# A change to a kernel

A Trainium2 kernel in raw Bass. Each change is traced through the code before it is run; then its result is given, and at the end why.

## The inputs

From the reference program:

~~~python
kernel_name = 'mk_perceiver_d1_seqx_r2_b2b66c'
~~~

The reference program's inputs, by name, type and shape:

~~~text
x: float32 [1, 256, 512]
ctx_1024: float32 [1, 25088, 512]
L0_xattn_Wq: float32 [512, 512]
L0_xattn_Wk: float32 [512, 512]
L0_xattn_Wv: float32 [512, 512]
L0_xattn_Wo: float32 [512, 512]
L0_attn_Wqk: float32 [512, 1024]
L0_attn_bqk: float32 [1024]
L0_attn_Wv: float32 [512, 512]
L0_attn_bv: float32 [512]
L0_attn_Wn: float32 [512, 16]
L0_attn_bn: float32 [16]
L0_attn_Wo: float32 [512, 512]
L0_attn_bo: float32 [512]
L0_ffn_w1_w: float32 [2048, 512]
L0_ffn_w1_s: float32 [2048]
L0_ffn_w2_w: float32 [2048, 512]
L0_ffn_w2_s: float32 [2048]
L0_ffn_h1_w: float32 [2048, 2048]
L0_ffn_h1_s: float32 [2048]
L0_ffn_h2_w: float32 [2048, 2048]
L0_ffn_h2_s: float32 [2048]
L0_ffn_w3_w: float32 [512, 2048]
L0_ffn_w3_s: float32 [512]
~~~

## The kernel

This version passes the check below. Parts that the changes do not touch are left out, as marked.

~~~python
from contextlib import ExitStack
import numpy as np
import concourse.bass as bass
from concourse import mybir
F32 = mybir.dt.float32
F32R = mybir.dt.float32r
BF16 = mybir.dt.bfloat16
ALU = mybir.AluOpType
ACT = mybir.ActivationFunctionType
P = 128
L = 256
E = 512
S = 25088
H = 16
D = E // H
HID = 2048
KE = E // P
KH = HID // P
LT = L // P
HG = P // D
G = H // HG
CH = 512
NC = S // CH
TC = CH // P
EPS = 1e-5
UNIT = KH * P
assert NC * CH == S and G == TC == KE
def f32(ap):
    return ap.bitcast(F32)
def layernorm(nc, dve, x, xn, stats, mv, link, var_ready, sd_ready, times, xn_ready):
# ... lines 31 to 38 left out
    for a in range(LT):
        nc.vector.tensor_scalar(xn[:, a, :], x[:, a, :], mv[:, a, 0:1], mv[:, a, 3:4],
                                ALU.subtract, ALU.mult).then_inc(xn_ready, 1)
class Chain:
    def __init__(self, engine, sem):
        self.engine, self.sem, self.n = engine, sem, 0
    def __call__(self, instruction):
# ... lines 46 to 52 stand in the diff
            return stack.enter_context(nc.sbuf_tensor(name, shape, dt))
        def sem(name):
            return stack.enter_context(nc.semaphore(name))
        wk_hi, wk_lo = sb("wk_hi", [P, KE, E], F32R), sb("wk_lo", [P, KE, E], F32R)
        wv_hi, wv_lo = sb("wv_hi", [P, KE, E], F32R), sb("wv_lo", [P, KE, E], F32R)
        raw = sb("ctx_raw", [P, KE, CH])
        c_hi, c_lo = sb("c_hi", [P, 2, KE, CH], F32R), sb("c_lo", [P, 2, KE, CH], F32R)
        kst = sb("k_stack", [P, 2, HG, G, CH], F32R)
        qst = sb("q_stack", [P, HG, G, L], F32R)
# ... lines 62 to 68 stand in the diff
        x_sb = probs[:, 1, 0, :].rearrange("p (a n) -> p a n", a=LT)
        xn = probs[:, 1, 1, :].rearrange("p (a n) -> p a n", a=LT)
        xnT = v[:, :, :].rearrange("p a n -> p (a n)").rearrange("p (k l) -> p k l", k=KE)
        sc = [stack.enter_context(nc.psum_tensor(f"sc{i}", [P, HG * L], F32)) for i in range(2)]
        kp = stack.enter_context(nc.psum_tensor("kp", [P, CH], F32))
        vp = stack.enter_context(nc.psum_tensor("vp", [P, E], F32))
        acc = stack.enter_context(nc.psum_tensor("acc", [P, G, L], F32))
        x_loaded, wq_loaded, wo_loaded = sem("x_loaded"), sem("wq_loaded"), sem("wox_loaded")
        wk_loaded, wv_loaded, ctx_loaded = sem("wk_loaded"), sem("wv_loaded"), sem("ctx_loaded")
        ident_zero, const_ready, chain = sem("ident_zero"), sem("const_ready"), sem("dve_chain")
        var_ready, sd_ready, xn_ready = sem("var_ready"), sem("sd_ready"), sem("xn_ready")
        xnT_made, xnT_ready, q_made = sem("xnT_made"), sem("xnT_ready"), sem("q_made")
        q_hi, q_lo, q_dup = sem("q_hi"), sem("q_lo"), sem("q_dup")
        wk_hi_done, wv_hi_done = sem("wk_hi_done"), sem("wv_hi_done")
        wk_split, wv_split = sem("wk_split"), sem("wv_split")
        ctx_hi, ctx_split = sem("ctx_hi"), sem("ctx_split")
# ... lines 85 to 90 stand in the diff
        SCALE = float(D) ** -0.5
        def q_of(j):
# ... lines 93 to 105 stand in the diff
        def _(sp):
            sp.dma_start(x_sb, x_rows).then_inc(x_loaded, 16)
            sp.dma_start(wk_raw, wkT).then_inc(wk_loaded, 16)
            sp.dma_start(wq_raw, wqT).then_inc(wq_loaded, 16)
            sp.dma_start(raw[:], ctxT[0]).then_inc(ctx_loaded, 16)
            sp.dma_start(wv_raw, wvT).then_inc(wv_loaded, 16)
            for c in (1, 2):
# ... lines 113 to 124 stand in the diff
            nc.gpsimd.memset(zeros[:], 0.0).then_inc(const_ready, 1)
            pool.wait_ge(ident_zero, 1)
            nc.gpsimd.affine_select(out=ident[:], in_=ident[:], compare_op=ALU.not_equal, fill=1.0,
                                    base=0, pattern=[[-1, P]], channel_multiplier=1).then_inc(const_ready, 1)
            pool.wait_ge(wv_hi_done, 1)
            nc.gpsimd.tensor_tensor(wv_lo[:], wv_raw, f32(wv_hi[:]), ALU.subtract).then_inc(wv_split, 1)
            pool.wait_ge(wv_split, 1)
            for j in range(HG):
                pool.wait_ge(q_hi, j + 1)
                if j:
                    pool.wait_ge(q_dup, j)
                nc.gpsimd.tensor_copy(qst[D:2 * D, j, :, :], qst[0:D, j, :, :]).then_inc(q_dup, 1)
# ... lines 137 to 142 stand in the diff
            nc.scalar.activation(mv[:, :, 2:3], mv[:, :, 2:3], ACT.Sqrt).then_inc(sd_ready, 1)
            def k_rows(u, par, g, source):
                act.wait_ge(k_made, u + 1)
                for j in range(HG):
                    nc.scalar.activation(kst[0:D, par, j, g, :], source[D * j:D * (j + 1), :],
                                         ACT.Copy).then_inc(k_hi, 1)
            def sigmoid(n, tile, t, g, first):
# ... lines 150 to 153 left out
            def rounded(hi, source, loaded, count, done):
                act.wait_ge(loaded, count)
                nc.scalar.activation(hi, source, ACT.Copy).then_inc(done, 1)
            rounded(wk_hi[:], wk_raw, wk_loaded, 16, wk_hi_done)
            rounded(c_hi[:, 0, :, :], raw[:], ctx_loaded, 16, ctx_hi)
            rounded(wv_hi[:], wv_raw, wv_loaded, 16, wv_hi_done)
            act.wait_ge(q_made, 1)
            for j in range(HG):
                nc.scalar.activation(qst[0:D, j, :, :], q_of(j), ACT.Copy, scale=SCALE).then_inc(q_hi, 1)
            for g in range(G):
# ... lines 164 to 170 stand in the diff
                        sigmoid(tile * G + g, tile, t, g, first)
                    if k_next:
                        k_rows(tile + TC, 1 - par, t, kp[:])
                    for g in (2, 3):
                        sigmoid(tile * G + g, tile, t, g, first)
            chunks(act, one)
        @block.vector
        def _(dve):
# ... lines 179 to 181 left out
            def split_chunk(c, par):
                dve.wait_ge(ctx_loaded, 16 * c + 16)
                nc.vector.tensor_copy(c_hi[:, par, :, :], raw[:]).then_inc(ctx_hi, 1)
                dve.wait_ge(ctx_hi, c + 1)
                nc.vector.tensor_tensor(c_lo[:, par, :, :], raw[:], f32(c_hi[:, par, :, :]),
                                        ALU.subtract).then_inc(ctx_split, 1)
            def k_rest(u, par, g, source):
                for j in range(HG):
                    dve.wait_ge(k_hi, u * HG + j + 1)
                    nc.vector.tensor_tensor(kst[D:2 * D, par, j, g, :], source[D * j:D * (j + 1), :],
                                            f32(kst[0:D, par, j, g, :]), ALU.subtract).then_inc(k_lo, 1)
                nc.vector.tensor_copy(kst[2 * D:3 * D, par, :, g, :],
                                      kst[0:D, par, :, g, :]).then_inc(k_dup, 1)
# ... lines 195 to 202 left out
            nc.vector.tensor_tensor(wk_lo[:], wk_raw, f32(wk_hi[:]), ALU.subtract).then_inc(wk_split, 1)
            dve.wait_ge(ctx_hi, 1)
            nc.vector.tensor_tensor(c_lo[:, 0, :, :], raw[:], f32(c_hi[:, 0, :, :]), ALU.subtract).then_inc(ctx_split, 1)
            for j in range(HG):
                dve.wait_ge(q_hi, j + 1)
                nc.vector.scalar_tensor_tensor(out=qst[2 * D:3 * D, j, :, :], in0=q_of(j), scalar=SCALE,
                                               in1=f32(qst[0:D, j, :, :]), op0=ALU.mult,
                                               op1=ALU.subtract).then_inc(q_lo, 1)
# ... lines 211 to 217 stand in the diff
                        dve.wait_ge(v_made, tile + 1)
                        split_chunk(c + 2, par)
                    if k_next:
                        k_rest(tile + TC, 1 - par, t, kp[:])
                    if k_next or t < TC - 1:
                        v_out(tile + 1, (t + 1) % 2, not (first and t == 0))
            chunks(dve, one)
            dve.wait_ge(probs_used, NC * TC)
            for g in range(G):
                nc.vector.tensor_copy(oT[:, g, :], acc[:, g, :]).then_inc(o_saved, 1)
            dve.wait_ge(x_loaded, 32)
            for a, projected in enumerate((kp, vp)):
                dve.wait_ge(o_projected, a + 1)
                nc.vector.tensor_tensor(x1[:, a, :], x1[:, a, :], projected[:], ALU.add).then_inc(x1_ready, 1)
            dve.wait_ge(x1_ready, LT)
        @block.tensor
        def _(pe):
# ... lines 235 to 238 left out
            for a in range(LT):
                pe.wait_ge(xn_ready, a + 1)
                for k in range(KE):
                    last = nc.tensor.transpose(sc[1][:, k * L + a * P:k * L + (a + 1) * P],
# ... lines 243 to 246 left out
            for g in range(G):
                for k in range(KE):
                    last = nc.tensor.matmul(sc[0][:, g * L:(g + 1) * L], wq_raw[:, k, g * P:(g + 1) * P],
                                            xnT[:, k, :], start=k == 0, stop=k == KE - 1)
            last.then_inc(q_made, 1)
            def k_project(u, par, g, to, free):
# ... lines 253 to 255 left out
                for w, c in ((wk_hi, c_hi), (wk_lo, c_hi), (wk_hi, c_lo)):
                    for k in range(KE):
                        last = nc.tensor.matmul(to, w[:, k, g * P:(g + 1) * P], c[:, par, k, :],
# ... lines 259 to 261 left out
            def v_project(m, par, t, free):
# ... lines 263 to 265 left out
                for c, w in ((c_hi, wv_hi), (c_hi, wv_lo), (c_lo, wv_hi)):
                    for k in range(KE):
                        last = nc.tensor.matmul(vp[:], c[:, par, k, t * P:(t + 1) * P], w[:, k, :],
# ... lines 269 to 271 left out
            def scores(n, par, t, g, free):
                if free:
                    pe.wait_ge(probs_ready, n - 1)
                for j in range(HG):
                    last = nc.tensor.matmul(sc[g % 2][:, j * L:(j + 1) * L],
                                            kst[0:3 * D, par, j, g, t * P:(t + 1) * P],
                                            qst[0:3 * D, j, g, :], start=True, stop=True)
                last.then_inc(scores_ready, 1)
            def weigh(tile, t):
                pe.wait_ge(v_ready, tile + 1)
                for g in range(G):
                    pe.wait_ge(probs_ready, tile * G + g + 1)
                    for j in range(HG):
                        h = g * HG + j
                        last = nc.tensor.matmul(acc[D * j:D * (j + 1), g, :], v[:, t % 2, h * D:(h + 1) * D],
                                                probs[:, t % 2, g, j * L:(j + 1) * L], start=False, stop=False,
                                                skip_group_check=True)
                last.then_inc(probs_used, 1)
            pe.wait_ge(wk_split, 1)
            pe.wait_ge(ctx_split, 1)
            for g in range(G):
                k_project(g, 0, g, k_first[g], False)
            pe.wait_ge(wv_split, 1)
            pe.wait_ge(k_lo, 2 * HG)
# ... lines 296 to 302 stand in the diff
                    pe.wait_ge(ctx_split, c + 2)
                for t in range(TC):
                    tile = c * TC + t
                    for g in (0, 1):
                        scores(tile * G + g, par, t, g, not (first and t == 0))
                    if k_next:
                        k_project(tile + TC, 1 - par, t, kp[:], True)
                    for g in (2, 3):
                        scores(tile * G + g, par, t, g, True)
                    if k_next or t < TC - 1:
                        ahead = t + 1 if t < TC - 1 else 0
                        v_project(tile + 1, par if ahead else 1 - par, ahead, True)
                    weigh(tile, t)
            chunks(pe, one)
            pe.wait_ge(wo_loaded, 16)
            for a, to in enumerate((kp, vp)):
                for g in range(G):
                    pe.wait_ge(o_saved, g + 1)
# ... lines 321 to 327 stand in the diff
    SW = L + P
    with ExitStack() as stack:
        def sb(name, shape, dt=F32):
            return stack.enter_context(nc.sbuf_tensor(name, shape, dt))
        def sem(name):
            return stack.enter_context(nc.semaphore(name))
        wqk_sb, wv_sb, wo_sb = sb("wqk_sb", [P, KE, 2 * E]), sb("wvs_sb", [P, KE, E]), sb("wos_sb", [P, KE, E])
        wn_sb, bqk_sb = sb("wn_sb", [P, KE, H]), sb("bqk_sb", [P, 2 * KE])
        bv_sb, bo_sb, bn_sb, bn_neg = sb("bv_sb", [P, E]), sb("bo_sb", [P, E]), sb("bn_sb", [H, 1]), sb("bn_neg", [H, 1])
# ... lines 337 to 342 stand in the diff
        st_p = stack.enter_context(nc.psum_tensor("st_p", [P, HG, 512], F32))
        cx_p = xT_psum[:, :, :].rearrange("p a n -> p (a n)").rearrange("p (g l) -> p g l", g=G)
        v_p, rows_p = st_p[:, 0:LT, :], st_p[:, LT:2 * LT, :].rearrange("p b n -> p (b n)").rearrange("p (g l) -> p g l", g=G)
        n_p = qk_p[1][0:H, 0, :]
        wqk_loaded, wv_loaded, bias_loaded, wo_loaded = (
            sem(n) for n in ("wqk_ld", "wvs_ld", "bias_ld", "wos_ld"))
        mask_one, heads_one, heads_step, const_ready = (
            sem("mask_one"), sem("heads_one"), sem("heads_step"), sem("const2_ready"))
        chain, var_ready, sd_ready, xn_ready = sem("chain2"), sem("var2"), sem("sd2"), sem("xn2_ready")
        xT_made, xT_ready, v_made, v_ready = sem("xT_made"), sem("xT_ready"), sem("vs_made"), sem("vs_ready")
        n_made, bn_ready, n_ready, rows_made, rows_ready = (
# ... lines 354 to 359 stand in the diff
        def _(sp):
            sp.dma_start(wv_sb[:], wv).then_inc(wv_loaded, 16)
            sp.dma_start(wn_sb[:], wn).then_inc(bias_loaded, 16)
            sp.dma_start(bqk_sb[:], bqk).then_inc(bias_loaded, 16)
            sp.dma_start(bn_sb[:], bn).then_inc(bias_loaded, 16)
            sp.dma_start(bv_sb[:], bv.partition_broadcast(P)).then_inc(bias_loaded, 16)
            sp.dma_start(bo_sb[:], bo.partition_broadcast(P)).then_inc(bias_loaded, 16)
# ... lines 367 to 375 stand in the diff
            nc.gpsimd.affine_select(out=heads[:], in_=heads[:], compare_op=ALU.is_ge, fill=0.0, base=0,
                                    pattern=[[P, G], [1, P]], channel_multiplier=-D).then_inc(heads_step, 1)
            pool.wait_ge(heads_step, 1)
            nc.gpsimd.affine_select(out=heads[:], in_=heads[:], compare_op=ALU.is_ge, fill=0.0, base=D - 1,
                                    pattern=[[-P, G], [-1, P]], channel_multiplier=D).then_inc(const_ready, 1)
            pool.wait_ge(mask_one, 1)
            for at in (0, L):
# ... lines 383 to 386 left out
        def _(act):
# ... lines 388 to 397 left out
            for q in range(AHEAD):
                act.wait_ge(raw_loaded[q], 16)
# ... lines 400 to 403 left out
        def _(dve):
# ... lines 405 to 412 left out
            for a in range(LT):
                nc.vector.tensor_tensor(x1[:, a, :], x1[:, a, :], bo_sb[:], ALU.add).then_inc(x1b_ready, 1)
            for a in range(LT):
                dve.wait_ge(v_made, a + 1)
                nc.vector.tensor_tensor(v[:, a, :], v_p[:, a, :], bv_sb[:], ALU.add).then_inc(v_ready, 1)
# ... lines 418 to 421 left out
            def masked(g):
                dve.wait_ge(st_made, g + 1)
                nc.vector.tensor_tensor(st[:, g * HG:(g + 1) * HG, :], st_p[:, :, 0:SW],
                                        mask[:].unsqueeze(1).to_broadcast([P, HG, SW]), ALU.mult).then_inc(st_ready, 1)
# ... lines 426 to 428 left out
            def w_rest(q):
                dve.wait_ge(w_rounded, q + 1)
                nc.vector.tensor_tensor(w_lo[:, q, :], raw[:, q, :], f32(w_hi[:, q, :]),
                                        ALU.subtract).then_inc(w_split, 1)
            keys(0)
            dve.wait_ge(rows_made, 1)
            nc.vector.tensor_copy(n_rows[:], rows_p).then_inc(rows_ready, 1)
            dve.wait_ge(rows_ready, 1)
            keys(1)
# ... lines 438 to 443 stand in the diff
            w_rest(0)
            masked(3)
            w_rest(1)
            dve.wait_ge(cx_made, 2)
            weighed(0)
            weighed(1)
            dve.wait_ge(cx_made, G)
            weighed(2)
            weighed(3)
            dve.wait_ge(x1b_ready, LT)
            for a in range(LT):
# ... lines 455 to 460 stand in the diff
        def _(pe):
            def transposed(done):
                for a in range(LT):
                    pe.wait_ge(xn_ready, done + a + 1)
                    for k in range(KE):
                        last = nc.tensor.transpose(xT_psum[:, a, k * P:(k + 1) * P],
                                                   xn[:, a, k * P:(k + 1) * P], ident[:])
                    last.then_inc(xT_made, 1)
            transposed(0)
            pe.wait_ge(wv_loaded, 16)
            for a in range(LT):
                pe.wait_ge(xT_ready, a + 1)
                for k in range(KE):
                    last = nc.tensor.matmul(v_p[:, a, :], xnT[:, k, a * P:(a + 1) * P], wv_sb[:, k, :],
                                            start=k == 0, stop=k == KE - 1)
                last.then_inc(v_made, 1)
            pe.wait_ge(bias_loaded, 16 * 5)
            for k in range(KE):
                last = nc.tensor.matmul(n_p, wn_sb[:, k, :], xnT[:, k, :], start=k == 0, stop=k == KE - 1)
            last.then_inc(n_made, 1)
            pe.wait_ge(wqk_loaded, 16)
            def queries_keys(g):
# ... lines 483 to 487 left out
                for b in range(2):
                    for k in range(KE):
                        last = nc.tensor.matmul(qk_p[g % 2][:, b, :], wqk_sb[:, k, b * E + g * P:b * E + (g + 1) * P],
                                                xnT[:, k, :], start=k == 0, stop=k == KE - 1)
                last.then_inc(qk_made, 1)
            def scores(g):
# ... lines 494 to 500 left out
                for j in range(HG):
                    rows = slice(D * j, D * (j + 1))
                    nc.tensor.matmul(st_p[:, j, 0:L], kT[rows, g, 0:P], qT[rows, g, :], start=True, stop=True)
                    last = nc.tensor.matmul(st_p[:, j, L:SW], kT[rows, g, P:L], qT[rows, g, P:L],
                                            start=True, stop=True)
                last.then_inc(st_made, 1)
            def weigh(g):
                pe.wait_ge(st_ready, g + 1)
                for s in range(LT):
                    for j in range(HG):
                        h = g * HG + j
                        last = nc.tensor.matmul(cx_p[D * j:D * (j + 1), g, s * P:L], v[:, s, h * D:(h + 1) * D],
                                                st[:, h, s * L:s * L + L - s * P], start=s == 0, stop=s == LT - 1)
                last.then_inc(cx_made, 1)
# ... lines 515 to 517 left out
            for g in range(G):
                last = nc.tensor.matmul(rows_p[:, g, :], heads[:, g, :], n_inv[:], start=True, stop=True)
            last.then_inc(rows_made, 1)
            queries_keys(1)
            scores(0)
            queries_keys(2)
            scores(1)
            weigh(0)
            queries_keys(3)
            scores(2)
            weigh(1)
# ... lines 529 to 534 stand in the diff
            for g in range(G):
                pe.wait_ge(cx_ready, g + 1)
                for a in range(LT):
                    last = nc.tensor.matmul(qk_p[a][:], cT[:, g, a * P:(a + 1) * P], wo_sb[:, g, :],
                                            start=g == 0, stop=g == G - 1)
                    if g == G - 1:
                        last.then_inc(out_made, 1)
            transposed(LT)
U1 = 2 * HID // (2 * 2 * P)
UH = KH
# ... lines 545 to 550 stand in the diff
def units(engine, one):
    for i in range(U1 // RING):
        for q in range(RING):
            one(1, i, q)
    for layer in (2, 3):
        with engine.Fori(0, UH // RING) as i:
            for q in range(RING):
# ... lines 558 to 564 stand in the diff
        def sb(name, shape, dt=F32):
            return stack.enter_context(nc.sbuf_tensor(name, shape, dt))
        def sem(name):
            return stack.enter_context(nc.semaphore(name))
        h_hi = [sb(f"h_hi{i}", [P, KH, L], F32R) for i in range(2)]
        h_lo = [sb(f"h_lo{i}", [P, KH, L], F32R) for i in range(2)]
        hf, gate = sb("hf", [P, 2, L]), sb("gate", [P, 2, L])
        scale = sb("scales", [P, 4, KH])
        s3_sb, y = sb("s3_sb", [P, E]), sb("y", [P, LT, E])
        ps = [stack.enter_context(nc.psum_tensor(f"ps{i}", [P, 2, L], F32)) for i in range(4)]
        py = [stack.enter_context(nc.psum_tensor(f"py{i}", [P, E], F32)) for i in range(LT)]
        scales_loaded, stored = sem("scales_ld"), sem("stored")
        sums_ready, act_ready, hf_ready = sem("sums_ready"), sem("act_ready"), sem("hf_ready")
        h_rounded, h_ready = sem("h_rounded"), sem("h_ready")
        x_rounded, x_split, y_step, y_ready = sem("x_rounded"), sem("x_split"), sem("y_step"), sem("y_ready")
        block = stack.enter_context(nc.Block())
        @block.sync
        def _(sp):
            for i, s in enumerate(scales):
                sp.dma_start(scale[:, i, :], s).then_inc(scales_loaded, 16)
            sp.dma_start(s3_sb[:], s3.partition_broadcast(P)).then_inc(scales_loaded, 16)
# ... lines 586 to 594 stand in the diff
            sp.wait_ge(stored, 16)
        @block.scalar
        def _(act):
            act.wait_ge(scales_loaded, 16 * 5)
            def w_round(layer, i, q):
                at = (q + AHEAD) % RING
                act.wait_ge(raw_loaded[at], i * 16 + 16 * (FIRST[layer] // RING + (q + AHEAD) // RING + 1))
                u = i * RING + (FIRST[layer] + q + AHEAD)
                if layer == 1 and u >= RING:
                    act.wait_ge(sums_ready, 2 * (u - RING + 1))
                elif layer > 1:
                    act.wait_ge(sums_ready, u + (U1 - RING + 1))
                nc.scalar.activation(w_hi[:, at, :], raw[:, at, :], ACT.Copy).then_inc(w_rounded, 1)
            def one(layer, i, q):
                if not (layer == 4 and q + AHEAD >= U3):
                    w_round(layer, i, q)
                if layer == 1:
                    for n in (2 * (i * RING + q), 2 * (i * RING + q) + 1):
                        act.wait_ge(sums_ready, n + 1)
                        if n >= 2:
                            act.wait_ge(hf_ready, n - 1)
                        nc.scalar.activation(gate[:, n % 2, :], ps[n % 4][:, 0, :], ACT.Silu,
                                             scale=scale[:, 0, n:n + 1]).then_inc(act_ready, 1)
                elif layer < 4:
                    n = i * RING + (TILE0[layer] + q)
                    act.wait_ge(sums_ready, n + 1)
                    act.wait_ge(h_ready, n - 1)
                    nc.scalar.activation(hf[:, q % 2, :], ps[q][:, 0, :], ACT.Gelu,
                                         scale=scale[:, layer, bass.ds(i * RING + q, 1)]).then_inc(act_ready, 1)
            units(act, one)
        @block.vector
        def _(dve):
# ... lines 627 to 643 left out
            def one(layer, i, q):
                if not (layer == 4 and q + AHEAD >= U3):
                    w_rest(layer, i, q)
                if layer == 1:
                    for n in (2 * (i * RING + q), 2 * (i * RING + q) + 1):
                        dve.wait_ge(act_ready, n + 1)
                        if n >= 2:
                            dve.wait_ge(h_ready, n - 1)
                        nc.vector.scalar_tensor_tensor(out=hf[:, n % 2, :], in0=ps[n % 4][:, 1, :],
                                                       scalar=scale[:, 1, n:n + 1], in1=gate[:, n % 2, :],
                                                       op0=ALU.mult, op1=ALU.mult).then_inc(hf_ready, 1)
                        dve.wait_ge(hf_ready, n + 1)
                        h_split(n, n, n % 2, 0)
                elif layer < 4:
                    n = i * RING + (TILE0[layer] + q)
                    dve.wait_ge(act_ready, n + 1)
                    h_split(n, i * RING + q, q % 2, layer % 2 ^ 1)
            units(dve, one)
            dve.wait_ge(sums_ready, 3 * KH + U3)
            for a in range(LT):
                nc.vector.tensor_tensor(y[:, a, :], py[a][:], s3_sb[:], ALU.mult).then_inc(y_step, 1)
            dve.wait_ge(y_step, LT)
            nc.vector.tensor_tensor(y[:], y[:], x2[:], ALU.add).then_inc(y_ready, 1)
# ... lines 667 to 731 stand in the diff
    a = {k: np.asarray(v) for k, v in inputs.items()}
    def rows_split(w):
        return w.reshape(-1, P, w.shape[1]).transpose(1, 0, 2)
    def out_tiles(w):
        return w.reshape(w.shape[0] // P, P, w.shape[1] // P, P).transpose(0, 3, 2, 1)
    w1, w2 = (out_tiles(a[f"L0_ffn_{n}_w"]).reshape(U1, 2, P, KE * P).transpose(0, 2, 1, 3) for n in ("w1", "w2"))
    arrays = {
        "x": a["x"],
        "ctxT": a["ctx_1024"][0].reshape(NC, CH, KE, P).transpose(0, 3, 2, 1),
        "wqT": rows_split(a["L0_xattn_Wq"].T),
        "wkT": rows_split(a["L0_xattn_Wk"].T),
        "wvT": rows_split(a["L0_xattn_Wv"].T),
        "woT": rows_split(a["L0_xattn_Wo"].T),
        "wqk": rows_split(a["L0_attn_Wqk"]),
        "bqk": a["L0_attn_bqk"].reshape(2 * KE, P).T,
# ... lines 747 to 756 stand in the diff
    }
    arrays = {f"{k}_dram": np.ascontiguousarray(v) for k, v in arrays.items()}
    nc = bacc.Bacc("TRN2", target_bir_lowering=False, num_devices=1)
    aps = [nc.dram_tensor(k, v.shape, mybir.dt.from_np(v.dtype), kind="ExternalInput").ap()
           for k, v in arrays.items()]
    out = nc.dram_tensor("out_dram", (1, L, E), F32, kind="ExternalOutput").ap()
# ... lines 763 to 765 left out
~~~

## The check

Each version is built for the chip and then run in the instruction-level simulator with its race detector on. The run must end, and the outputs must be finite and agree with the reference within bounds. A version can fail by a data race, a semaphore race, a deadlock, NaN or inf, wrong values, a read of memory that it has not written, or a refusal by the build. The simulator fills memory that was never written with NaN and refuses most reads of bytes that still belong to an earlier tile.

## Change 1, to the kernel above

~~~diff
--- before.py
+++ after.py
@@ -46,7 +46,7 @@
         self.n += 1
         instruction.then_inc(self.sem, 1)
         self.engine.wait_ge(self.sem, self.n)
-def cross_attention(nc, x, ctxT, wqT, wkT, wvT, woT, keep):
+def cross_attention(nc, x, ctxT, wqT, wkT, wvT, woT, w_all, keep):
     ident, x1 = keep["ident"], keep["x1"]
     with ExitStack() as stack:
         def sb(name, shape, dt=F32):
@@ -62,7 +62,11 @@
         v = sb("v", [P, 2, E])
         probs = sb("probs", [P, 2, G, HG * L])
         stats, mv = sb("ln_stats", [P, LT, 6]), sb("ln_mv", [P, LT, 4])
-        zeros, oT, wo_sb = sb("zeros", [P, 512], BF16), sb("oT", [P, G, L]), sb("wox_sb", [P, KE, E])
+        zeros = sb("zeros", [P, 512], BF16)
+        piece, piece_hi = sb("piece", [P, 2, PIECE]), sb("piece_hi", [P, PIECE], F32R)
+        rest = sb("rest", [P, PIECE])
+        exact = keep["exact"]
+        oT, wo_sb = v[:, :, :].rearrange("p a n -> p (a n)").rearrange("p (g l) -> p g l", g=G), raw
         wk_raw = probs[:, 0, 0:2, :].rearrange("p a b -> p (a b)").rearrange("p (k n) -> p k n", k=KE)
         wv_raw = probs[:, 0, 2:4, :].rearrange("p a b -> p (a b)").rearrange("p (k n) -> p k n", k=KE)
         wq_raw = probs[:, 1, 2:4, :].rearrange("p a b -> p (a b)").rearrange("p (k n) -> p k n", k=KE)
@@ -85,6 +89,9 @@
         k_made, k_hi, k_lo, k_dup = sem("k_made"), sem("k_hi"), sem("k_lo"), sem("k_dup")
         v_made, v_ready = sem("v_made"), sem("v_ready")
         scores_ready, probs_ready, probs_used = sem("scores_ready"), sem("probs_ready"), sem("probs_used")
+        piece_loaded = [sem(f"piece_loaded{i}") for i in range(2)]
+        piece_rounded, piece_used = sem("piece_rounded"), sem("piece_used")
+        exact_zero, exact_counted = sem("exact_zero"), sem("exact_counted")
         o_saved, o_projected, x1_ready = sem("o_saved"), sem("o_projected"), sem("x1_ready")
         block = stack.enter_context(nc.Block())
         x_rows = x[0].rearrange("(a p) n -> p a n", p=P)
@@ -93,13 +100,14 @@
             return sc[0][D * j:D * (j + 1), :].rearrange("p (g l) -> p g l", g=G)
         k_first = (kp[:], vp[:], sc[1][:, 0:CH], sc[1][:, CH:2 * CH])
         LOOPED = (NC - 5) // 2 * 2
+        assert LOOPED == UNITS and UNIT == TC * PIECE
         def chunks(engine, one):
             def flags(c):
-                return c == 0, c + 1 < NC, c + 2 < NC, c + 3 < NC
+                return c == 0, c + 1 < NC, c + 2 < NC, c + 3 < NC, False
             one(0, 0, *flags(0))
             with engine.Fori(0, LOOPED // 2) as i:
-                one(i * 2 + 1, 1, False, True, True, True)
-                one(i * 2 + 2, 0, False, True, True, True)
+                one(i * 2 + 1, 1, False, True, True, True, True)
+                one(i * 2 + 2, 0, False, True, True, True, True)
             for c in range(LOOPED + 1, NC):
                 one(c, c % 2, *flags(c))
         @block.sync
@@ -113,12 +121,21 @@
                 sp.wait_ge(ctx_split, c)
                 sp.dma_start(raw[:], ctxT[c]).then_inc(ctx_loaded, 16)
             sp.dma_start(x1[:], x_rows).then_inc(x_loaded, 16)
-            sp.dma_start(wo_sb[:], woT).then_inc(wo_loaded, 16)
-            def one(c, par, first, k_next, split_next, load_next):
+            for n in range(2):
+                sp.dma_start(piece[:, n, :], w_all[0][:, n * PIECE:(n + 1) * PIECE]).then_inc(piece_loaded[n], 16)
+            def one(c, par, first, k_next, split_next, load_next, looped):
                 if load_next:
                     sp.wait_ge(ctx_split, c + 3)
                     sp.dma_start(raw[:], ctxT[c + 3]).then_inc(ctx_loaded, 16)
+                if looped:
+                    for n in range(2, TC + 2):
+                        u = c - 1 if n < TC else c % UNITS
+                        sp.wait_ge(piece_used, c * TC + (n - 2 - TC + 1))
+                        sp.dma_start(piece[:, n % 2, :], w_all[u][:, n % TC * PIECE:(n % TC + 1) * PIECE]
+                                     ).then_inc(piece_loaded[n % 2], 16)
             chunks(sp, one)
+            sp.wait_ge(ctx_split, NC)
+            sp.dma_start(wo_sb[:], woT).then_inc(wo_loaded, 16)
         @block.gpsimd
         def _(pool):
             nc.gpsimd.memset(ident[:], 0.0).then_inc(ident_zero, 1)
@@ -137,6 +154,21 @@
             pool.wait_ge(q_dup, HG)
             pool.wait_ge(ctx_hi, 2)
             nc.gpsimd.tensor_tensor(c_lo[:, 1, :, :], raw[:], f32(c_hi[:, 1, :, :]), ALU.subtract).then_inc(ctx_split, 1)
+            pool.wait_ge(ctx_split, 2)
+            nc.gpsimd.memset(exact[:], 0.0).then_inc(exact_zero, 1)
+            pool.wait_ge(exact_zero, 1)
+            with pool.Fori(0, UNITS) as u:
+                for t in range(TC):
+                    n = u * TC + t
+                    pool.wait_ge(piece_loaded[t % 2], u * (TC // 2 * 16) + (t // 2 + 1) * 16)
+                    nc.gpsimd.tensor_copy(piece_hi[:], piece[:, t % 2, :]).then_inc(piece_rounded, 1)
+                    pool.wait_ge(piece_rounded, n + 1)
+                    nc.gpsimd.tensor_tensor(rest[:], piece[:, t % 2, :], f32(piece_hi[:]),
+                                            ALU.subtract).then_inc(piece_used, 1)
+                    pool.wait_ge(piece_used, n + 1)
+                    nc.gpsimd.scalar_tensor_tensor(out=exact[:], in0=rest[:], scalar=0.0, in1=exact[:],
+                                                   op0=ALU.is_equal, op1=ALU.add).then_inc(exact_counted, 1)
+                    pool.wait_ge(exact_counted, n + 1)
         @block.scalar
         def _(act):
             act.wait_ge(var_ready, 1)
@@ -164,7 +196,7 @@
                 k_rows(g, 0, g, k_first[g])
                 if g == 1:
                     rounded(c_hi[:, 1, :, :], raw[:], ctx_loaded, 32, ctx_hi)
-            def one(c, par, first, k_next, split_next, load_next):
+            def one(c, par, first, k_next, split_next, load_next, looped):
                 for t in range(TC):
                     tile = c * TC + t
                     for g in (0, 1):
@@ -211,7 +243,7 @@
             for g in range(G):
                 k_rest(g, 0, g, k_first[g])
             v_out(0, 0, False)
-            def one(c, par, first, k_next, split_next, load_next):
+            def one(c, par, first, k_next, split_next, load_next, looped):
                 for t in range(TC):
                     tile = c * TC + t
                     if t == TC - 1 and split_next:
@@ -296,7 +328,7 @@
             v_project(0, 0, 0, False)
             pe.wait_ge(q_lo, HG)
             pe.wait_ge(q_dup, HG)
-            def one(c, par, first, k_next, split_next, load_next):
+            def one(c, par, first, k_next, split_next, load_next, looped):
                 pe.wait_ge(k_lo, (c + 1) * G * HG)
                 pe.wait_ge(k_dup, (c + 1) * G)
                 if k_next:
@@ -321,7 +353,7 @@
                     last = nc.tensor.matmul(to[:], oT[:, g, a * P:(a + 1) * P], wo_sb[:, g, :],
                                             start=g == 0, stop=g == G - 1)
                 last.then_inc(o_projected, 1)
-def self_attention(nc, wqk, bqk, wv, bv, wn, bn, wo, bo, w12, keep):
+def self_attention(nc, wqk, bqk, wv, bv, wn, bn, wo, bo, w_all, keep):
     ident, x1, x2, xT_psum = keep["ident"], keep["x1"], keep["x2"], keep["xT_psum"]
     raw, raw_loaded, w_hi, w_lo = keep["raw"], keep["raw_loaded"], keep["w_hi"], keep["w_lo"]
     w_rounded, w_split = keep["w_rounded"], keep["w_split"]
@@ -337,6 +369,7 @@
         xn, xnT = sb("xn1", [P, LT, E]), sb("xn1T", [P, KE, L])
         qT, kT, v = sb("qT", [P, G, L]), sb("kT", [P, G, L]), sb("vs", [P, LT, E])
         n_inv, heads, n_rows = sb("n_inv", [H, L]), sb("heads", [H, G, P]), sb("n_rows", [P, G, L])
+        ones, inexact, differs = sb("ones", [P, 1]), sb("inexact", [P, 1]), sb("differs", [P, PIECE])
         mask, st, cT = sb("mask", [P, SW]), sb("st", [P, H, SW]), sb("cT", [P, G, L])
         stats, mv = sb("ln2_stats", [P, LT, 6]), sb("ln2_mv", [P, LT, 4])
         qk_p = [stack.enter_context(nc.psum_tensor(f"qk_p{i}", [P, 2, L], F32)) for i in range(2)]
@@ -354,6 +387,8 @@
             sem("n_made"), sem("bn_ready"), sem("n_ready"), sem("rows_made"), sem("rows_ready"))
         qk_made, q_ready, k_ready = sem("qk_made"), sem("qs_ready"), sem("ks_ready")
         st_made, st_ready, cx_made, cx_ready = sem("st_made"), sem("st_ready"), sem("cx_made"), sem("cx_ready")
+        differs_ready, inexact_ready = sem("differs_ready"), sem("inexact_ready")
+        ones_ready, inexact_made = sem("ones_ready"), sem("inexact_made")
         x1b_ready, out_made, x2_ready = sem("x1b_ready"), sem("out_made"), sem("x2_ready")
         block = stack.enter_context(nc.Block())
         @block.sync
@@ -367,9 +402,10 @@
             sp.dma_start(wqk_sb[:], wqk).then_inc(wqk_loaded, 16)
             sp.dma_start(wo_sb[:], wo).then_inc(wo_loaded, 16)
             for q in range(RING):
-                sp.dma_start(raw[:, q, :], w12[q]).then_inc(raw_loaded[q], 16)
+                sp.dma_start(raw[:, q, :], w_all[q]).then_inc(raw_loaded[q], 16)
         @block.gpsimd
         def _(pool):
+            nc.gpsimd.memset(ones[:], 1.0).then_inc(ones_ready, 1)
             nc.gpsimd.memset(heads[:], 1.0).then_inc(heads_one, 1)
             nc.gpsimd.memset(mask[:], 1.0).then_inc(mask_one, 1)
             pool.wait_ge(heads_one, 1)
@@ -438,6 +474,10 @@
             dve.wait_ge(const_ready, 3)
             masked(0)
             keys(2)
+            nc.vector.tensor_scalar(differs[:], keep["exact"][:], float(PIECES), None,
+                                    ALU.not_equal).then_inc(differs_ready, 1)
+            dve.wait_ge(differs_ready, 1)
+            nc.vector.tensor_reduce(inexact[:], differs[:], mybir.AxisListType.X, ALU.max).then_inc(inexact_ready, 1)
             masked(1)
             keys(3)
             masked(2)
@@ -455,6 +495,8 @@
                 dve.wait_ge(out_made, a + 1)
                 nc.vector.tensor_tensor(x2[:, a, :], qk_p[a][:].rearrange("p b n -> p (b n)"), x1[:, a, :],
                                         ALU.add).then_inc(x2_ready, 1)
+            dve.wait_ge(inexact_made, 1)
+            nc.vector.tensor_copy(keep["any_inexact"][:], st_p[0:1, 0, 0:1]).then_inc(keep["inexact_ready"], 1)
             dve.wait_ge(x2_ready, LT)
             layernorm(nc, dve, x2, xn, stats, mv, link, var_ready, sd_ready, 2, xn_ready)
         @block.tensor
@@ -529,6 +571,10 @@
             scores(3)
             weigh(2)
             weigh(3)
+            pe.wait_ge(ones_ready, 1)
+            pe.wait_ge(inexact_ready, 1)
+            pe.wait_ge(st_ready, G)
+            nc.tensor.matmul(st_p[0:1, 0, 0:1], inexact[:], ones[:], start=True, stop=True).then_inc(inexact_made, 1)
             pe.wait_ge(wo_loaded, 16)
             pe.wait_ge(q_ready, G)
             pe.wait_ge(k_ready, G)
@@ -545,6 +591,9 @@
 U3 = KH // 4
 RING = 4
 AHEAD = 2
+UNITS = U1 + 2 * UH + U3
+PIECE = 512
+PIECES = UNITS * UNIT // PIECE
 FIRST = {1: 0, 2: U1, 3: U1 + UH, 4: U1 + 2 * UH}
 TILE0 = {1: 0, 2: KH, 3: 2 * KH}
 assert not any(n % RING for n in FIRST.values()) and U3 == RING
@@ -558,7 +607,7 @@
                 one(layer, i, q)
     for q in range(RING):
         one(4, 0, q)
-def mlp(nc, w12, wh1, wh2, w3, scales, s3, out, keep):
+def mlp(nc, w_all, scales, s3, out, keep):
     x2, xT_psum, raw, raw_loaded = keep["x2"], keep["xT_psum"], keep["raw"], keep["raw_loaded"]
     w_hi, w_lo, w_rounded, w_split = keep["w_hi"], keep["w_lo"], keep["w_rounded"], keep["w_split"]
     with ExitStack() as stack:
@@ -586,9 +635,8 @@
             def one(layer, i, q):
                 if layer == 1 and i == 0:
                     return
-                source = {1: w12, 2: wh1, 3: wh2, 4: w3}[layer]
                 sp.wait_ge(w_split, i * RING + (FIRST[layer] + q - RING + 1))
-                sp.dma_start(raw[:, q, :], source[i * RING + q]).then_inc(raw_loaded[q], 16)
+                sp.dma_start(raw[:, q, :], w_all[i * RING + (FIRST[layer] + q)]).then_inc(raw_loaded[q], 16)
             units(sp, one)
             sp.wait_ge(y_ready, 1)
             sp.dma_start(out[0].rearrange("(a p) n -> p a n", p=P), y[:]).then_inc(stored, 16)
@@ -667,65 +715,79 @@
         @block.tensor
         def _(pe):
             pe.wait_ge(x_split, LT)
-            def one(layer, i, q):
-                pe.wait_ge(w_split, i * RING + (FIRST[layer] + q + 1))
-                if layer == 1:
-                    hi = w_hi[:, q, :].rearrange("p (w o k n) -> p w o k n", w=2, o=2, k=KE)
-                    lo = w_lo[:, q, :].rearrange("p (w o k n) -> p w o k n", w=2, o=2, k=KE)
-                    for o in range(2):
-                        n = 2 * (i * RING + q) + o
-                        if n >= 4:
-                            pe.wait_ge(hf_ready, n - 3)
-                        for w in range(2):
+            def multiply(exact):
+                def terms(w_hi, w_lo, x_hi, x_lo):
+                    return ((w_hi, x_hi), (w_hi, x_lo)) if exact else ((w_hi, x_hi), (w_lo, x_hi), (w_hi, x_lo))
+                passes = 2 if exact else 3
+                def one(layer, i, q):
+                    pe.wait_ge(w_split, i * RING + (FIRST[layer] + q + 1))
+                    if layer == 1:
+                        hi = w_hi[:, q, :].rearrange("p (w o k n) -> p w o k n", w=2, o=2, k=KE)
+                        lo = w_lo[:, q, :].rearrange("p (w o k n) -> p w o k n", w=2, o=2, k=KE)
+                        for o in range(2):
+                            n = 2 * (i * RING + q) + o
+                            if n >= 4:
+                                pe.wait_ge(hf_ready, n - 3)
+                            for w in range(2):
+                                m = 0
+                                for wt, x in terms(hi, lo, h_hi[1], h_lo[1]):
+                                    for k in range(KE):
+                                        last = nc.tensor.matmul(ps[n % 4][:, w, :], wt[:, w, o, k, :], x[:, k, :],
+                                                                start=m == 0, stop=m == passes * KE - 1)
+                                        m += 1
+                            last.then_inc(sums_ready, 1)
+                    elif layer < 4:
+                        hi = w_hi[:, q, :].rearrange("p (k n) -> p k n", k=KH)
+                        lo = w_lo[:, q, :].rearrange("p (k n) -> p k n", k=KH)
+                        src = layer % 2
+                        pe.wait_ge(h_ready, TILE0[layer])
+                        pe.wait_ge(act_ready, i * RING + (TILE0[layer] + q - 3))
+                        m = 0
+                        for wt, x in terms(hi, lo, h_hi[src], h_lo[src]):
+                            for k in range(KH):
+                                last = nc.tensor.matmul(ps[q][:, 0, :], wt[:, k, :], x[:, k, :],
+                                                        start=m == 0, stop=m == passes * KH - 1)
+                                m += 1
+                        last.then_inc(sums_ready, 1)
+                    else:
+                        hi = w_hi[:, q, :].rearrange("p (k n) -> p k n", k=4)
+                        lo = w_lo[:, q, :].rearrange("p (k n) -> p k n", k=4)
+                        pe.wait_ge(h_ready, 3 * KH)
+                        for a in range(LT):
+                            rows = slice(a * P, (a + 1) * P)
                             m = 0
-                            for wt, x in ((hi, h_hi[1]), (lo, h_hi[1]), (hi, h_lo[1])):
-                                for k in range(KE):
-                                    last = nc.tensor.matmul(ps[n % 4][:, w, :], wt[:, w, o, k, :], x[:, k, :],
-                                                            start=m == 0, stop=m == 3 * KE - 1)
+                            for wt, x in terms(hi, lo, h_hi[0], h_lo[0]):
+                                for k in range(4):
+                                    last = nc.tensor.matmul(py[a][:], x[:, 4 * q + k, rows], wt[:, k, :],
+                                                            start=q == 0 and m == 0,
+                                                            stop=q == U3 - 1 and m == passes * 4 - 1)
                                     m += 1
                         last.then_inc(sums_ready, 1)
-                elif layer < 4:
-                    hi = w_hi[:, q, :].rearrange("p (k n) -> p k n", k=KH)
-                    lo = w_lo[:, q, :].rearrange("p (k n) -> p k n", k=KH)
-                    src = layer % 2
-                    pe.wait_ge(h_ready, TILE0[layer])
-                    pe.wait_ge(act_ready, i * RING + (TILE0[layer] + q - 3))
-                    m = 0
-                    for wt, x in ((hi, h_hi[src]), (lo, h_hi[src]), (hi, h_lo[src])):
-                        for k in range(KH):
-                            last = nc.tensor.matmul(ps[q][:, 0, :], wt[:, k, :], x[:, k, :],
-                                                    start=m == 0, stop=m == 3 * KH - 1)
-                            m += 1
-                    last.then_inc(sums_ready, 1)
-                else:
-                    hi = w_hi[:, q, :].rearrange("p (k n) -> p k n", k=4)
-                    lo = w_lo[:, q, :].rearrange("p (k n) -> p k n", k=4)
-                    pe.wait_ge(h_ready, 3 * KH)
-                    for a in range(LT):
-                        rows = slice(a * P, (a + 1) * P)
-                        m = 0
-                        for x, wt in ((h_hi[0], hi), (h_hi[0], lo), (h_lo[0], hi)):
-                            for k in range(4):
-                                last = nc.tensor.matmul(py[a][:], x[:, 4 * q + k, rows], wt[:, k, :],
-                                                        start=q == 0 and m == 0, stop=q == U3 - 1 and m == 11)
-                                m += 1
-                    last.then_inc(sums_ready, 1)
-            units(pe, one)
+                units(pe, one)
+            pe.wait_ge(keep["inexact_ready"], 1)
+            count = nc.tensor.value_load(keep["any_inexact"][:], min_val=0, max_val=P)
+            with pe.If(count > 0):
+                multiply(exact=False)
+            with pe.Else():
+                multiply(exact=True)
 def build(nc, x, ctxT, wqT, wkT, wvT, woT, wqk, bqk, wv, bv, wn, bn, wo, bo,
-          w12, wh1, wh2, w3, s1, s2, sh1, sh2, s3, out):
+          w_all, s1, s2, sh1, sh2, s3, out):
     with ExitStack() as stack:
         def sb(name, shape, dt=F32):
             return stack.enter_context(nc.sbuf_tensor(name, shape, dt))
         keep = {"ident": sb("ident", [P, P]), "x1": sb("x1", [P, LT, E])}
-        cross_attention(nc, x, ctxT, wqT, wkT, wvT, woT, keep)
-        keep |= {"x2": sb("x2", [P, LT, E]), "raw": sb("w_raw", [P, RING, UNIT]),
+        keep["exact"] = sb("exact", [P, PIECE])
+        cross_attention(nc, x, ctxT, wqT, wkT, wvT, woT, w_all, keep)
+        keep |= {"any_inexact": sb("any_inexact", [1, 1], mybir.dt.int32),
+                 "inexact_ready": stack.enter_context(nc.semaphore("any_inexact_ready")),
+                 "x2": sb("x2", [P, LT, E]), "raw": sb("w_raw", [P, RING, UNIT]),
                  "w_hi": sb("w_hi", [P, RING, UNIT], F32R), "w_lo": sb("w_lo", [P, RING, UNIT], F32R),
                  "xT_psum": stack.enter_context(nc.psum_tensor("xT_psum", [P, LT, E], F32)),
                  "raw_loaded": [stack.enter_context(nc.semaphore(f"raw_loaded{q}")) for q in range(RING)],
                  "w_rounded": stack.enter_context(nc.semaphore("w_rounded")),
                  "w_split": stack.enter_context(nc.semaphore("w_split"))}
-        self_attention(nc, wqk, bqk, wv, bv, wn, bn, wo, bo, w12, keep)
-        mlp(nc, w12, wh1, wh2, w3, (s1, s2, sh1, sh2), s3, out, keep)
+        self_attention(nc, wqk, bqk, wv, bv, wn, bn, wo, bo, w_all, keep)
+        mlp(nc, w_all, (s1, s2, sh1, sh2), s3, out, keep)
 def kernel(**inputs):
     from concourse import bacc
     from concourse.bass_utils import run_bass_kernel_spmd
@@ -747,10 +809,11 @@
         "wv": rows_split(a["L0_attn_Wv"]), "bv": a["L0_attn_bv"],
         "wn": rows_split(a["L0_attn_Wn"]), "bn": a["L0_attn_bn"].reshape(H, 1),
         "wo": rows_split(a["L0_attn_Wo"]), "bo": a["L0_attn_bo"],
-        "w12": np.stack([w1, w2], axis=2).reshape(U1, P, UNIT),
-        "wh1": out_tiles(a["L0_ffn_h1_w"]).reshape(UH, P, UNIT),
-        "wh2": out_tiles(a["L0_ffn_h2_w"]).reshape(UH, P, UNIT),
-        "w3": a["L0_ffn_w3_w"].T.reshape(U3, 4, P, E).transpose(0, 2, 1, 3).reshape(U3, P, UNIT),
+        "w_all": np.concatenate([
+            np.stack([w1, w2], axis=2).reshape(U1, P, UNIT),
+            out_tiles(a["L0_ffn_h1_w"]).reshape(UH, P, UNIT),
+            out_tiles(a["L0_ffn_h2_w"]).reshape(UH, P, UNIT),
+            a["L0_ffn_w3_w"].T.reshape(U3, 4, P, E).transpose(0, 2, 1, 3).reshape(U3, P, UNIT)]),
         "s1": a["L0_ffn_w1_s"].reshape(KH, P).T, "s2": a["L0_ffn_w2_s"].reshape(KH, P).T,
         "sh1": a["L0_ffn_h1_s"].reshape(KH, P).T, "sh2": a["L0_ffn_h2_s"].reshape(KH, P).T,
         "s3": a["L0_ffn_w3_s"],
~~~

### Trace

1. Hunks, in order.
- `cross_attention` gains `w_all`. It adds `piece` [P,2,512], `piece_hi`, `rest` and the kept `exact`; `oT` becomes a view of `v`, and `wo_sb` becomes `raw`.
- Semaphores `piece_loaded[0..1]`, `piece_rounded`, `piece_used`, `exact_zero`, `exact_counted` are added.
- `chunks` passes a fifth flag, `looped`, to all five engines' `one`.
- The sync queue streams weight pieces and loads `woT` last.
- Pool counts pieces that equal their F32R rounding.
- `self_attention` adds `ones`, `inexact`, `differs`, two DVE reductions, one matmul into `st_p[0:1, 0, 0:1]` and a copy to `any_inexact`.
- `mlp` reads one `w_all`; PE branches between two and three passes.
- `build` and `kernel` rename and concatenate the inputs.

2. Constants. U1 = 4096/512 = 8, UH = 16, U3 = 4, so UNITS = 8+32+4 = 44. NC = 49 and LOOPED = 44, so `LOOPED == UNITS` holds. UNIT = 2048 = 4*512. PIECES = 176. The names are module globals read only at call time, so their later definition is harmless.

3. Space. Cross attention in KiB: weights 32, raw 8, c 32, kst 64, qst 16, v 4, probs 32, zeros 1, piece 4, piece_hi 2, rest 2 make 197; ident 0.5, x1 4, exact 2 give 203.5 plus about 80 bytes, against about 208. The old form was about 205.5, so the total shrinks. Self attention: kept tensors 106.5, own tensors about 94.8, together about 201.3. It fits.

4. Can `woT` overwrite `raw` too early? `sp.wait_ge(ctx_split, NC)` needs 49 increments, one per chunk. Each follows the subtraction that reads `raw`, and each subtraction waits for `ctx_hi`, which covers the rounding read. The last context load is ordered by the same chain. PE waits `wo_loaded` 16. This closes.

5. Is `oT` over `v` safe? DVE writes `oT` after `dve.wait_ge(probs_used, NC * TC)`, that is, after every `weigh` has read `v`. Each `weigh` waited for `v_ready`, so the earlier DVE writes completed too. PE reads after `o_saved`. Closed.

6. Piece loop, first trip. Before the loop, slots 0 and 1 get pieces 0 and 1 of unit 0, each +16. At c=1:
- n=2: wait `piece_used >= 4 + (2-2-4+1) = 1`; unit 0, piece 2, slot 0.
- n=3: wait 2; unit 0, piece 3.
- n=4: wait 3; `u = 1 % 44 = 1`, piece 0.
- n=5: wait 4; unit 1, piece 1.

Pool u=0: t=0 needs slot 0 at 16, t=2 needs slot 0 at 32; u=1, t=0 needs 48. These are loads one, two and three of slot 0. Each reload waits for the subtraction that was the last reader of the slot, so two loads of a slot are never outstanding together.

7. Middle trip c=23: waits 89, 90, 91, 92; units 22, 22, 23, 23. Pool u=22, t=0 uses the piece loaded at c=22 with n=4. Can sync and Pool block each other? Each sync wait names a piece already loaded, and Pool in this loop waits only on pieces and itself. No cycle. The context load stands before the piece waits and depends on DVE splits, which themselves wait on no piece semaphore; the context loads they need stand earlier in sync's queue. Closed.

8. Last trip c=44: n=2,3 load unit 43, pieces 2 and 3. n=4: wait `176 - 1 = 175`, `u = 44 % 44 = 0`, loads unit 0 piece 0 into slot 0. n=5: wait 176, loads piece 1 into slot 1. These two loads have no consumer. Who waits for them? Each slot receives 1 + 44*2 = 89 loads, final count 1424. Pool's greatest wait is u=43, t=2 or 3: `43*32 + 32 = 1408`, or 88 loads. No other printed line names `piece_loaded`. Sync ends with the `woT` load and does not wait for it. So one +16 on each `piece_loaded` and one write to each half of `piece` are waited for by nothing.

9. What happens to them next? The `ExitStack` of `cross_attention` returns both semaphores and `piece`. The later functions allocate semaphores the same way and count their waits from zero, so a returned semaphore that is reused has to be cleared. No wait of its own orders an unobserved DMA increment before such a clear. For memory, `piece` starts at about 195.6 KiB; in self attention the tail of `st` and `cT` lie there, written by DVE.

10. Does the later `woT` load order them? PE waits `wo_loaded` 16, and all of these loads have 128 partitions. The Trainium skill's page on DMA states that a semaphore increment is strongly ordered after earlier writes from that same SDMA engine, which covers the data if all use the same 16 engines. The same page still says completion is not FIFO per issuing engine and that a dependent access should wait on that DMA's own completion semaphore. The checker's treatment of this is not printed. Step 9's suspicion remains open toward failure.

11. Pool hazards. `piece_hi` and `rest` are reused only after `exact_counted >= n+1`; each dependent step waits on its producer. `exact` is zeroed under `exact_zero`. All operands are SBUF, so no PSUM rule is met. The in-place add names identical elements.

12. Self attention. DVE `differs` then `inexact` are separated by `differs_ready`. `ones` is written by Pool under `ones_ready`. The PE matmul waits `st_ready` 4, so `masked(3)` has left `st_p`. DVE copies after `inexact_made`, converting fp32 to int32 in SBUF. PE does not wait on DVE's later work before this matmul, so there is no cycle.

13. MLP. PE loads the count after `inexact_ready`, bound 0..128, matching a sum of 128 zeros or ones. Both arms signal `sums_ready` equally: two per unit in layer 1, one later. Stops are `passes * KE - 1`, `passes * KH - 1` or `passes * 4 - 1` and match the loops. Dropping `w_lo` happens only when every residual is zero, so values hold. `w_all` offsets FIRST = 0, 8, 24, 40 match the concatenation.

14. Weighing. Values, space, slots and deadlock close. The one defect is the surplus pair at c=44: no wait names its increments on `piece_loaded` before the semaphores and buffer are given back. The semaphore reuse comes at the end of the first phase, before the writes of `st` and `cT`, so a semaphore race is ranked ahead of the memory race; a checker that credits queue order would let both through.

Verdict before the run: it fails with a semaphore race (chance of passing: 42 in 100).

### Result

The version was refused by the build.

~~~text
ValueError: I-213: Engine Pool is invalid for TensorScalarPtr instruction. Must be DVE. A scalar_tensor_tensor runs only on the Vector engine (DVE), and the compiler refuses the program. Use nc.vector.scalar_tensor_tensor
  line 826, in kernel: build(nc, *aps, out)
  line 780, in build: cross_attention(nc, x, ctxT, wqT, wkT, wvT, woT, w_all, keep)
  line 139, in cross_attention: @block.gpsimd
  line 169, in _: nc.gpsimd.scalar_tensor_tensor(out=exact[:], in0=rest[:], scalar=0.0, in1=exact[:],
~~~

## Trying a fix

The build refuses `nc.gpsimd.scalar_tensor_tensor` at line 169: the message says that Pool is invalid for its TensorScalarPtr instruction, which must be on DVE. Change 1 added this call in the piece loop, where it compares `rest` with 0.0 and adds the flag to `exact`. Step 11 checked the loop's hazards but not the engine. A repair on Pool has to do without this instruction. Moving the call to DVE would put each piece into that queue's order and need a handshake. Staying on Pool is simpler: `tensor_tensor` with `ALU.is_equal` compares the piece with `piece_hi` directly and writes the flag into `rest`, and a second `tensor_tensor` adds it. No other printed `nc.gpsimd` call is a `scalar_tensor_tensor`; the remaining printed ones are on `nc.vector`.

~~~diff
--- before.py
+++ after.py
@@ -165,8 +165,7 @@
                     pool.wait_ge(piece_rounded, n + 1)
                     nc.gpsimd.tensor_tensor(rest[:], piece[:, t % 2, :], f32(piece_hi[:]),
-                                            ALU.subtract).then_inc(piece_used, 1)
+                                            ALU.is_equal).then_inc(piece_used, 1)
                     pool.wait_ge(piece_used, n + 1)
-                    nc.gpsimd.scalar_tensor_tensor(out=exact[:], in0=rest[:], scalar=0.0, in1=exact[:],
-                                                   op0=ALU.is_equal, op1=ALU.add).then_inc(exact_counted, 1)
+                    nc.gpsimd.tensor_tensor(exact[:], rest[:], exact[:], ALU.add).then_inc(exact_counted, 1)
                     pool.wait_ge(exact_counted, n + 1)
         @block.scalar
~~~

Both replaced operations use `tensor_tensor`, which Pool already runs elsewhere. The semaphores keep one increment per piece, the comparison is still the last reader of `piece`, and a fully exact position still reaches 176; no space is added. Open risks are whether Pool accepts `is_equal` between tensors, the newly reached `value_load` and `If`, and the unawaited pair of loads at c=44 from steps 8 to 10. These keep the odds moderate. Chance of passing: 60 in 100.

The patched version was refused by the build.

~~~text
AssertionError: tensor_tensor on nc.gpsimd: is_equal with in0 dt.float32, in1 dt.float32 and out dt.float32 has no Pool-engine datapath: with a floating-point out the Pool engine runs only pow, or add, subtract and mult on floating-point inputs (neuron-cc: NCC_IBIR766 "the Pool engine only supports pow/add/subtract/mult for float TensorTensor", or NCC_IXCG966 / NCC_IXCG083 when in0 is a 32- or 64-bit integer); use nc.vector.tensor_tensor
  line 825, in kernel: build(nc, *aps, out)
  line 779, in build: cross_attention(nc, x, ctxT, wqT, wkT, wvT, woT, w_all, keep)
  line 139, in cross_attention: @block.gpsimd
  line 166, in _: nc.gpsimd.tensor_tensor(rest[:], piece[:, t % 2, :], f32(piece_hi[:]),
~~~

### A second try, on top of the first

The first try removed line 169's refusal, but its patch fell short: line 166 now fails because Pool's float `tensor_tensor` has no `is_equal`. For float inputs, the message leaves add, subtract, mult and pow. The repair restores the subtraction, squares `rest`, and adds the square to `exact`. Squares cannot cancel, so zero marks exact pieces, and `differs` must compare with 0.0 instead of PIECES. The square and sum each signal `exact_counted`: 2n+1 and 2n+2. Keeping this on Pool avoids another DVE handshake. Separately, step 8's unconsumed loads would leave `piece` and both semaphores with writes pending when returned. Sync therefore waits for each slot's 89 loads, 89*16 = 1424 = 32*UNITS + 16. This second mend closes that printed hazard; the message does not report it.

~~~diff
--- before.py
+++ after.py
@@ -135,4 +135,6 @@
                                      ).then_inc(piece_loaded[n % 2], 16)
             chunks(sp, one)
+            for n in range(2):
+                sp.wait_ge(piece_loaded[n], 32 * UNITS + 16)
             sp.wait_ge(ctx_split, NC)
             sp.dma_start(wo_sb[:], woT).then_inc(wo_loaded, 16)
@@ -165,8 +167,10 @@
                     pool.wait_ge(piece_rounded, n + 1)
                     nc.gpsimd.tensor_tensor(rest[:], piece[:, t % 2, :], f32(piece_hi[:]),
-                                            ALU.is_equal).then_inc(piece_used, 1)
+                                            ALU.subtract).then_inc(piece_used, 1)
                     pool.wait_ge(piece_used, n + 1)
+                    nc.gpsimd.tensor_tensor(rest[:], rest[:], rest[:], ALU.mult).then_inc(exact_counted, 1)
+                    pool.wait_ge(exact_counted, u * (2 * TC) + (2 * t + 1))
                     nc.gpsimd.tensor_tensor(exact[:], rest[:], exact[:], ALU.add).then_inc(exact_counted, 1)
-                    pool.wait_ge(exact_counted, n + 1)
+                    pool.wait_ge(exact_counted, u * (2 * TC) + (2 * t + 2))
         @block.scalar
         def _(act):
@@ -474,5 +478,5 @@
             masked(0)
             keys(2)
-            nc.vector.tensor_scalar(differs[:], keep["exact"][:], float(PIECES), None,
+            nc.vector.tensor_scalar(differs[:], keep["exact"][:], 0.0, None,
                                     ALU.not_equal).then_inc(differs_ready, 1)
             dve.wait_ge(differs_ready, 1)
~~~

The message itself admits subtract, mult and add on Pool, so its refusal should go. Each dependent step waits for its producer, the counter ends at 352, and both loading slots are drained before the phase ends. No space is added. A residual so tiny that its square underflows would count as zero, dropping only a negligible term. The newly reached `value_load` and `If` are the main remaining risks. Chance of passing: 74 in 100.

The patched version passed the check.

The run confirms that the build accepts subtract, `mult` and add on Pool and that the values hold in the check; the patched version was not run on a chip. The patch cures the fault. It gives up the exact comparison: "so zero marks exact pieces" is false for a nonzero residual whose square underflows to zero. The need of the new `piece_loaded` waits is not proven, so the second try's "would leave" says too much.

## Why change 1 failed

Two rules, both from the messages, matter here. A `scalar_tensor_tensor` belongs to the Vector engine alone; this one refused change 1. A float `tensor_tensor` on Pool may add, subtract, multiply or take a power, but not compare; this one refused the first try. Before the change, Pool's printed calls were `memset`, `affine_select`, `tensor_copy` and a subtracting `tensor_tensor`, and the printed calls of the fused form stood on `nc.vector`, so neither rule was met.

On a chip. The build refuses this version, so no program exists and nothing reaches a chip.

The trace in hindsight. Step 11 left out the deciding question. It checked the Pool loop for waits and memory, stating "All operands are SBUF, so no PSUM rule is met" and that the in-place add names identical elements. It did not ask whether Pool may execute the instruction. That the kernel's other printed calls of it are all on `nc.vector` marked this one as a new pairing of engine and instruction, the thing to settle before any race.

Steps 8 to 10 raised the surplus loads at `c=44`, and step 14 ranked them first. Their count stands: 89 loads per slot, a greatest wait of 1408 against a final 1424. The patched version waits for these loads. Step 9's account of semaphore reuse and clearing was inference, and its address for `piece` assumed an allocation order. Step 14's "The one defect" and the verdict's semaphore race were wrong, since the build refused the program before any race could be judged.

Step 1 also misread two hunks, without bearing on the result. `looped` goes to the `one` of four engines, since Pool has its own `Fori` loop and does not call `chunks`. Of the two DVE instructions that work out `inexact` from `exact`, only the `tensor_reduce` is a reduction.

To carry over. When a change adds an instruction to Pool, check first that this engine may run both the instruction and its operation on that dtype. Here `scalar_tensor_tensor` belongs to the Vector engine alone and a float `tensor_tensor` on Pool cannot compare; legal operands and correct waits do not help.
